# Output staged in the `wt` ring instead of in place in the `xt` ring, with the input reload, the store and the `wt` reuse wait reordered to match

A Trainium2 kernel in raw Bass, reviewed for correctness before it was run.

## The reference

~~~python
import numpy as np
import jax
import jax.numpy as jnp
def _softmax(x, axis=-1):
    return jax.nn.softmax(x, axis=axis)
def _gelu(x):
    return jax.nn.gelu(x, approximate=True)
def _silu(x):
    return jax.nn.silu(x)
def _sigmoid(x):
    return jax.nn.sigmoid(x)
def _layernorm(x, axis=-1, eps=1e-5):
    m = jnp.mean(x, axis=axis, keepdims=True)
    v = jnp.var(x, axis=axis, keepdims=True)
    return (x - m) / jnp.sqrt(v + eps)
def _scatter_add(tgt, idx, src, axis=0):
    return tgt.at[idx].add(src)
def _segment_sum(src, seg, n):
    return jax.ops.segment_sum(src, seg, n)
kernel_name = 'mk_conv_preact_d1_conv_nchw128_fff1d3'
def setup_inputs(seed: int = 0):
    np.random.seed(seed)
    _w = jnp.asarray
    def _rec_inputs():
        import jax
        import jax.numpy as jnp
        _gk = jax.random.key(seed)
        x = -0.0003972 + 0.9999 * jax.random.normal(jax.random.fold_in(_gk, 1), (64, 128, 64, 25), jnp.float32)
        return x
    x = _rec_inputs()
    def _L0_conv_setup():
        import jax, jax.numpy as jnp
        import numpy as np
        N_HEAD = 8
        key = jax.random.key(seed)
        ks = jax.random.split(key, 5)
        N, C, T, V = (64, 128, 64, 25)
        x = jax.random.normal(ks[0], (N, C, T, V), dtype=jnp.float32)
        Wa = jax.random.normal(ks[1], (C, C), dtype=jnp.float32) * (1.0 / np.sqrt(C))
        ba = jax.random.normal(ks[2], (C,), dtype=jnp.float32) * 0.01
        Wp = jax.random.normal(ks[3], (C, C), dtype=jnp.float32) * (1.0 / np.sqrt(C))
        bp = jax.random.normal(ks[4], (C,), dtype=jnp.float32) * 0.01
        temp = jnp.ones((N_HEAD, 1), dtype=jnp.float32)
        denom_bias = jnp.zeros((N_HEAD, 1, 1), dtype=jnp.float32)
        return {'x': x, 'Wa': Wa, 'ba': ba, 'Wp': Wp, 'bp': bp, 'temp': temp, 'denom_bias': denom_bias}
    _L0_conv_all = _L0_conv_setup()
    _L0_conv_in = {k: v for k, v in _L0_conv_all.items() if k in ('Wa', 'ba', 'Wp', 'bp', 'temp', 'denom_bias', )}
    del _L0_conv_all
    return {
        "x": x,
        "L0_conv_Wa": _L0_conv_in["Wa"],
        "L0_conv_ba": _L0_conv_in["ba"],
        "L0_conv_Wp": _L0_conv_in["Wp"],
        "L0_conv_bp": _L0_conv_in["bp"],
        "L0_conv_temp": _L0_conv_in["temp"],
        "L0_conv_denom_bias": _L0_conv_in["denom_bias"],
    }
def reference(x, L0_conv_Wa, L0_conv_ba, L0_conv_Wp, L0_conv_bp, L0_conv_temp, L0_conv_denom_bias):
    import jax
    import jax.numpy as jnp
    def _L0_conv_ref(x, Wa, ba, Wp, bp, temp, denom_bias):
        import jax, jax.numpy as jnp
        import numpy as np
        N_HEAD = 8
        N, C, T, V = x.shape
        H = N_HEAD
        hd = C // H
        res = x
        w = jnp.einsum('nctv,oc->notv', x, Wa) + ba[None, :, None, None]
        w = w.reshape(N, H, hd, T, V).transpose(0, 1, 3, 4, 2).reshape(N, H, T * V, hd)
        w_sq = w * w
        denom = jnp.maximum(jnp.cumsum(w_sq, axis=2), 1e-12)
        w_normed = w_sq / denom + denom_bias
        tmp = jnp.sum(w_normed, axis=-1) * temp
        Pi = jax.nn.softmax(tmp, axis=2)
        dots = jnp.cumsum(w_sq * Pi[..., None], axis=2) / (jnp.cumsum(Pi, axis=2) + 1e-08)[..., None]
        attn = 1.0 / (1.0 + dots)
        y = -(w * Pi[..., None]) * attn
        y = y.reshape(N, H, T, V, hd).transpose(0, 1, 4, 2, 3).reshape(N, C, T, V)
        y = jnp.einsum('nctv,oc->notv', y, Wp) + bp[None, :, None, None]
        y = y + res
        return jax.nn.relu(y)
    def _gn(v, G=32, eps=1e-5):
        B_, C_, H_, W_ = v.shape
        g = v.reshape(B_, G, C_ // G, H_, W_)
        m = jnp.mean(g, axis=(2, 3, 4), keepdims=True)
        s = jnp.var(g, axis=(2, 3, 4), keepdims=True)
        return ((g - m) / jnp.sqrt(s + eps)).reshape(v.shape)
    def _ln_c(v, eps=1e-6):
        m = jnp.mean(v, axis=1, keepdims=True)
        s = jnp.var(v, axis=1, keepdims=True)
        return (v - m) / jnp.sqrt(s + eps)
    def _ln_t(v, eps=1e-5):
        m = jnp.mean(v, axis=-1, keepdims=True)
        s = jnp.var(v, axis=-1, keepdims=True)
        return (v - m) / jnp.sqrt(s + eps)
    def _to_tokens(v):
        B_, C_, H_, W_ = v.shape
        return v.reshape(B_, C_, H_ * W_).transpose(0, 2, 1)
    def _from_tokens(t, like):
        B_, C_, H_, W_ = like.shape
        return t.transpose(0, 2, 1).reshape(B_, C_, H_, W_)
    x = x + _L0_conv_ref(_gn(x), L0_conv_Wa, L0_conv_ba, L0_conv_Wp, L0_conv_bp, L0_conv_temp, L0_conv_denom_bias)
    return x
_drawn_inputs = setup_inputs
def setup_inputs(seed=0):
    import zlib
    import numpy as np
    out = dict(_drawn_inputs(seed))
    spreads = {'L0_conv_temp': (1.0, 0.6), 'L0_conv_denom_bias': (0.0, 2.0)}
    factors = {'L0_conv_Wa': 25.622, 'L0_conv_ba': 200.0, 'L0_conv_Wp': 25.876, 'L0_conv_bp': 8.0}
    for name, (base, spread) in spreads.items():
        noise = np.random.default_rng([zlib.crc32(name.encode()), seed]).standard_normal(out[name].shape)
        drawn = base * np.exp(spread * noise) if base else spread * noise
        out[name] = jnp.asarray(drawn.astype(out[name].dtype))
    for name, factor in factors.items():
        out[name] = (out[name] * factor).astype(out[name].dtype)
    return out
~~~

## The kernel before

This version passed the check below.

~~~python
import concourse.bass as bass
from concourse import mybir
from contextlib import ExitStack
N, C, T, V = 64, 128, 64, 25
TV = T * V
HEADS, GROUPS = 8, 32
HD = C // HEADS
BATCH, QUARTERS, EIGHTHS, PARTS = 2, 4, 8, 3
Q, EI = TV // QUARTERS, TV // EIGHTHS
HALF = TV // 2
RING = 8
STAT, WIDE, HEAD, SOFT, SCAN, PROJ, STORE = 0, 1, 2, 4, 5, 6, 7
SLOTS = N + STORE
GN_EPS, CUM_EPS, DENOM_MIN = 1e-5, 1e-8, 1e-12
FLOOR = 2.0 ** -64
LN_SCALE = 2.0 ** -32
MATRICES = ["ident", "group4", "mean_spread", "before", "same", "same_eps", "first_eps", "shift"]
BANK = 512
def pieces(lo, hi):
    out = []
    while lo < hi:
        end = min(hi, (lo // BANK + 1) * BANK)
        out.append((lo, end))
        lo = end
    return out
def conv_preact(nc, x, wa_t, wp_t, chan, rows, mats, sel, pick, group32, out):
    f32, bf16 = mybir.dt.float32, mybir.dt.bfloat16
    ALU, ACT, AX = mybir.AluOpType, mybir.ActivationFunctionType, mybir.AxisListType
    x_v = x.rearrange("n c t v -> n c (t v)")
    out_v = out.rearrange("n c t v -> n c (t v)")
    with ExitStack() as ctx:
        def sb(name, shape, dtype=f32):
            return ctx.enter_context(nc.sbuf_tensor(name, shape, dtype))
        def sem(name):
            return ctx.enter_context(nc.semaphore(name))
        xt = [sb(f"x{i}", [C, TV]) for i in range(RING)]
        wt = [sb(f"w{i}", [C, TV]) for i in range(RING)]
        wsq1 = [sb(f"wsq1_{i}", [C, TV]) for i in range(RING)]
        wsq = [sb(f"wsq{i}", [C, TV]) for i in range(2)]
        cum = [sb(f"cum{i}", [C, TV]) for i in range(2)]
        wa_sb, wp_sb = sb("wa", [C, C]), sb("wp", [C, C])
        wa_scaled = [sb(f"wa_scaled{i}", [C, C]) for i in range(2)]
        residual = [sb(f"residual{i}", [C, C]) for i in range(RING)]
        m_sb = sb("mats", [C, len(MATRICES), C])
        mat = {name: m_sb[:, i, :] for i, name in enumerate(MATRICES)}
        sel_f = sb("sel_f", [PARTS * 32, 2 * BATCH, C])
        sel_sb = sb("sel", [PARTS * 32, 2 * BATCH, C], bf16)
        pick_sb = sb("pick", [C, 2 * BATCH, 32])
        headw = sb("headw", [C, 2 * BATCH, 32])
        group_sb = sb("group32", [C, GROUPS])
        chan_sb = sb("chan", [C, 3])
        rows_sb = sb("rows", [C, 2 + EIGHTHS])
        c_row = sb("c_row", [C, 1])
        eps_gn = sb("eps_gn", [C, 1])
        gsum = sb("gsum", [C, RING])
        negm = sb("negm", [C, RING])
        ssq = sb("ssq", [C, RING])
        lvar = sb("lvar", [C, RING])
        rstd = sb("rstd", [C, RING])
        rstd1 = sb("rstd1", [C, RING])
        nmr = sb("nmr", [C, RING])
        bias_w = sb("bias_w", [C, RING])
        bias_o = sb("bias_o", [C, RING])
        E = sb("E", [C, EI])
        Ef = sb("Ef", [C, EI + 1])
        D = sb("D", [C, EI])
        spread_f = sb("spread_f", [C, 2, EI])
        rest = sb("rest", [C, 2, EI])
        parts = sb("parts", [C, PARTS, 2 * EI], bf16)
        stack = [sb(f"stack{i}", [PARTS * 32, QUARTERS, 2 * EI], bf16) for i in range(2)]
        rho, Nr = spread_f[:, 0, :], spread_f[:, 1, :]
        qmax, qmax8, rmax, ebias, esum = (sb("qmax", [C, 1]), sb("qmax8", [C, EIGHTHS]), sb("rmax", [C, 1]),
                                          sb("ebias", [C, 1]), sb("esum", [C, 1]))
        sums = sb("sums", [C, 2])
        nrs = sb("nrs", [C, 1])
        units = [ctx.enter_context(nc.psum_tensor(f"unit{i}", [C, 2 * BANK], f32)) for i in range(3)]
        head_ps = ctx.enter_context(nc.psum_tensor("head_ps", [C, BANK], f32))
        stat_ps = ctx.enter_context(nc.psum_tensor("stat_ps", [C, BANK], f32))
        W_UNITS, O_UNIT, R_UNITS, N_UNITS = (0, 1), 2, (0, 1), (0, 1)
        consts_loaded, setup_dve = sem("consts_loaded"), sem("setup_dve")
        x_loaded = [sem(f"x_loaded{i}") for i in range(RING)]
        stored = [sem(f"stored{i}") for i in range(RING)]
        gsum_ps, gsum_done, mean_ps, negm_done = sem("gsum_ps"), sem("gsum_done"), sem("mean_ps"), sem("negm_done")
        ssq_done, var_ps, lvar_done, rstd_done = sem("ssq_done"), sem("var_ps"), sem("lvar_done"), sem("rstd_done")
        nmr_done, bias_o_done, bias_ps, bias_w_done = (sem("nmr_done"), sem("bias_o_done"), sem("bias_ps"),
                                                       sem("bias_w_done"))
        wa_scaled_done, rstd1_done, residual_done = sem("wa_scaled_done"), sem("rstd1_done"), sem("residual_done")
        w_ps, wsq_done, w_done = sem("w_ps"), sem("wsq_done"), sem("w_done")
        cum_done, clamp_done, lncum_done, rcum_done = (sem("cum_done"), sem("clamp_done"), sem("lncum_done"),
                                                       sem("rcum_done"))
        wsq1_done, ratio_done, head_done = sem("wsq1_done"), sem("ratio_done"), sem("head_done")
        qmax_done, qmax8_done, qmax_ps, rmax_done, ebias_done = (sem("qmax_done"), sem("qmax8_done"), sem("qmax_ps"),
                                                                 sem("rmax_done"), sem("ebias_done"))
        e_done, floor_done, sums_ps, sums_done, d_done = (sem("e_done"), sem("floor_done"), sem("sums_ps"),
                                                          sem("sums_done"), sem("d_done"))
        prev_done, nrs_done, neg_done, re_done, rho_done, q_done, n_done = (sem("prev_done"), sem("nrs_done"), sem("neg_done"), sem("re_done"),
                                                                  sem("rho_done"), sem("q_done"), sem("n_done"))
        hi_done, rest_done, mid_done, lo_done = sem("hi_done"), sem("rest_done"), sem("mid_done"), sem("lo_done")
        stacked = [sem("stacked0"), sem("stacked1")]
        pool_passed, sp_passed = sem("pool_passed"), sem("sp_passed")
        rho_ps, g_done, lng_done, rg_done = sem("rho_ps"), sem("g_done"), sem("lng_done"), sem("rg_done")
        n_ps, wn_done, y_done, o_ps, o_done = sem("n_ps"), sem("wn_done"), sem("y_done"), sem("o_ps"), sem("o_done")
        loads = [(wa_sb, wa_t), (wp_sb, wp_t), (m_sb, mats), (sel_f, sel), (pick_sb, pick), (group_sb, group32),
                 (chan_sb, chan), (rows_sb, rows)]
        SETUP = 16 * len(loads)
        def halves(h):
            return slice(h * HALF, (h + 1) * HALF)
        def run_slots(eng, slot, last_turn=N // RING):
            for k in range(RING):
                slot(k, 0, k, lambda lag, k=k: k - lag >= 0)
            with eng.Fori(1, last_turn) as turn:
                for u in range(RING):
                    slot(turn * RING + u, turn, u, lambda lag: True)
            for k in range(last_turn * RING, SLOTS):
                slot(k, k // RING, k % RING, lambda lag, k=k: k - lag < N)
        def batches(turn, u):
            return turn * (RING // BATCH) + ((u - SOFT) // BATCH + 1)
        def softmax_slot(u, there):
            return u % BATCH == 0 and there(SOFT)
        block = ctx.enter_context(nc.Block())
        @block.sync
        def _(sp):
            for t, src in loads:
                sp.dma_start(t[:], src).then_inc(consts_loaded, 16)
            for n in range(RING):
                sp.dma_start(xt[n][:, :], x_v[n, :, :]).then_inc(x_loaded[n], 16)
            def slot(k, turn, u, there):
                if there(STORE):
                    up = (u - STORE) % RING
                    sp.wait_ge(o_done, 2 * (k - STORE) + 2)
                    sp.dma_start(out_v[k - STORE, :, :], xt[up][:, :]).then_inc(stored[up], 16)
                    if not isinstance(k, int) or k + 1 < N:
                        sp.wait_ge(stored[up], 16 * (turn + (u - STORE) // RING + 1))
                        sp.dma_start(xt[up][:, :], x_v[k + 1, :, :]).then_inc(x_loaded[up], 16)
                if softmax_slot(u, there):
                    b1 = batches(turn, u)
                    at = (u // BATCH) % 2
                    if there(STORE):
                        sp.wait_ge(n_ps, 2 * (k - STORE) + 2)
                        sp.sem_inc(sp_passed, 1)
                    for p, done in enumerate((hi_done, mid_done, lo_done)):
                        sp.wait_ge(done, b1)
                        sp.sem_inc(sp_passed, 1)
                        for j in range(QUARTERS):
                            sp.dma_start(stack[at][32 * p:32 * p + 32, j, :],
                                         parts[32 * j:32 * j + 32, p, :]).then_inc(stacked[at], 16)
            run_slots(sp, slot, N // RING - 1)
            for u in range(RING):
                sp.wait_ge(stored[u], 16 * (N // RING))
        @block.tensor
        def _(pe):
            pe.wait_ge(consts_loaded, SETUP)
            pe.wait_ge(setup_dve, 4)
            def slot(k, turn, u, there):
                softmax = softmax_slot(u, there)
                b1 = batches(turn, u)
                def spread(lag, which, done_sem, unit_of, free):
                    s, at = (u - lag) % BATCH, ((u - lag + SOFT) // BATCH) % 2
                    rows_done = QUARTERS * PARTS * 16
                    pe.wait_ge(stacked[at], rows_done * (turn * (RING // BATCH // 2) + ((u - lag) // BATCH // 2 + 1)))
                    for h in range(2):
                        free(h)
                        for odd in range(2):
                            for j in (2 * h, 2 * h + 1):
                                start = (2 * (j % 2) + odd) * EI
                                for lo, hi in pieces(start, start + EI):
                                    src = which * EI + lo - start
                                    last = nc.tensor.matmul(units[unit_of[h]][:, lo:hi],
                                                            sel_sb[:, odd * BATCH + s, :],
                                                            stack[at][:, j, src:src + hi - lo], start=True,
                                                            stop=True, skip_group_check=True)
                        last.then_inc(done_sem, 1)
                def spread_n():
                    def free(h):
                        pe.wait_ge(g_done, 2 * (k - SCAN) + h + 1)
                    spread(SCAN, 1, n_ps, N_UNITS, free)
                def spread_rho():
                    def free(h):
                        if there(WIDE):
                            pe.wait_ge(w_done, 2 * (k - WIDE) + h + 1)
                        else:
                            pe.wait_ge(wn_done, 2 * (k - SCAN - 1) + h + 1)
                    spread(SCAN, 0, rho_ps, R_UNITS, free)
                def wide(h):
                    if h == 0:
                        pe.wait_ge(wa_scaled_done, k - WIDE + 1)
                    if True:
                        if there(SCAN + 1):
                            pe.wait_ge(wn_done, 2 * (k - SCAN - 1) + h + 1)
                        elif there(HEAD):
                            pe.wait_ge(w_done, 2 * (k - HEAD) + h + 1)
                        for lo, hi in pieces(0, HALF):
                            last = nc.tensor.matmul(units[W_UNITS[h]][:, lo:hi], wa_scaled[(u - WIDE) % 2][:, :],
                                                    xt[(u - WIDE) % RING][:, h * HALF + lo:h * HALF + hi],
                                                    start=True, stop=True)
                        last.then_inc(w_ps, 1)
                def project(h):
                    up = (u - PROJ) % RING
                    if h == 0:
                        pe.wait_ge(residual_done, k - PROJ + 1)
                    if h == 1 or there(PROJ + 1):
                        pe.wait_ge(o_done, 2 * (k - PROJ) + h)
                    cuts = pieces(0, HALF)
                    for lo, hi in cuts:
                        nc.tensor.matmul(units[O_UNIT][:, lo:hi], residual[up][:, :],
                                         xt[up][:, h * HALF + lo:h * HALF + hi], start=True, stop=False)
                    if h == 0:
                        pe.wait_ge(y_done, k - PROJ + 1)
                    for lo, hi in cuts:
                        last = nc.tensor.matmul(units[O_UNIT][:, lo:hi], wp_sb[:, :],
                                                wt[up][:, h * HALF + lo:h * HALF + hi], start=False, stop=True)
                    last.then_inc(o_ps, 1)
                def heads():
                    s = (u - HEAD) % BATCH
                    pe.wait_ge(ratio_done, k - HEAD + 1)
                    if s == 0 and there(SOFT):
                        pe.wait_ge(sums_done, b1)
                        pe.wait_ge(prev_done, b1)
                    for odd in range(2):
                        for j in range(QUARTERS):
                            at = (2 * j + odd) * EI
                            last = nc.tensor.matmul(head_ps[32 * j:32 * j + 32, 0:EI],
                                                    headw[:, odd * BATCH + s, :],
                                                    cum[(u - HEAD) % 2][:, at:at + EI],
                                                    start=(s == 0 and odd == 0), stop=(s == BATCH - 1 and odd == 1),
                                                    skip_group_check=True)
                    last.then_inc(head_done, 1)
                def row_max():
                    pe.wait_ge(qmax8_done, b1)
                    nc.tensor.matmul(head_ps[:, EI:EI + EIGHTHS], mat["same"], qmax8[:, :], start=True, stop=True,
                                     skip_group_check=True).then_inc(qmax_ps, 1)
                def row_sums():
                    pe.wait_ge(floor_done, b1)
                    col = head_ps[:, Q:Q + 1]
                    nc.tensor.matmul(col, mat["before"], esum[:, :], start=True, stop=False, skip_group_check=True)
                    nc.tensor.matmul(col, mat["same_eps"], esum[:, :], start=False, stop=True, skip_group_check=True)
                    nc.tensor.matmul(head_ps[:, Q + 1:Q + 2], mat["same"], esum[:, :], start=True, stop=True,
                                     skip_group_check=True)
                    col = head_ps[:, Q + 2:Q + 3]
                    nc.tensor.matmul(col, mat["shift"], Ef[:, EI:EI + 1], start=True, stop=False,
                                     skip_group_check=True)
                    nc.tensor.matmul(col, mat["first_eps"], esum[:, :], start=False, stop=True,
                                     skip_group_check=True).then_inc(sums_ps, 1)
                def group_sums():
                    pe.wait_ge(x_loaded[u], (turn + 1) * 16)
                    if there(STAT + 1):
                        pe.wait_ge(bias_w_done, k)
                    for j in range(QUARTERS):
                        last = nc.tensor.matmul(stat_ps[32 * j:32 * j + 32, 0:Q], group_sb[:, :],
                                                xt[u][:, j * Q:(j + 1) * Q], start=True, stop=True,
                                                skip_group_check=True)
                    last.then_inc(gsum_ps, 1)
                def group_mean():
                    pe.wait_ge(gsum_done, k + 1)
                    nc.tensor.matmul(stat_ps[:, Q:Q + 1], mat["mean_spread"], gsum[:, u:u + 1], start=True,
                                     stop=True, skip_group_check=True).then_inc(mean_ps, 1)
                def group_var():
                    pe.wait_ge(ssq_done, k + 1)
                    nc.tensor.matmul(stat_ps[:, Q + 1:Q + 2], mat["group4"], ssq[:, u:u + 1], start=True,
                                     stop=True, skip_group_check=True).then_inc(var_ps, 1)
                def bias():
                    pe.wait_ge(nmr_done, k + 1)
                    nc.tensor.matmul(stat_ps[:, Q + 2:Q + 3], wa_sb[:, :], nmr[:, u:u + 1], start=True, stop=True,
                                     skip_group_check=True).then_inc(bias_ps, 1)
                if there(STAT):
                    group_sums()
                if there(WIDE):
                    wide(0)
                if there(STAT):
                    group_mean()
                if there(WIDE):
                    wide(1)
                if softmax:
                    row_max()
                if there(PROJ):
                    project(0)
                if there(SCAN):
                    spread_rho()
                if there(STAT):
                    group_var()
                if there(PROJ):
                    project(1)
                if softmax:
                    row_sums()
                if there(STAT):
                    bias()
                if there(HEAD):
                    heads()
                if there(SCAN):
                    spread_n()
            run_slots(pe, slot)
        @block.scalar
        def _(act):
            act.preload_act_table_set("natural_log_exp_and_others")
            act.wait_ge(setup_dve, 4)
            def slot(k, turn, u, there):
                b1 = batches(turn, u)
                m, um = k - WIDE, (u - WIDE) % RING
                c = cum[(u - WIDE) % 2]
                g = wsq1[(u - SCAN) % RING]
                if there(WIDE):
                    act.wait_ge(bias_w_done, m + 1)
                    if there(WIDE + 2):
                        act.wait_ge(ratio_done, m - 1)
                    if there(PROJ + 1):
                        act.wait_ge(o_ps, 2 * (k - PROJ - 1) + 2)
                    for h in range(2):
                        act.wait_ge(w_ps, 2 * m + h + 1)
                        ps = units[W_UNITS[h]][:, 0:HALF]
                        act.activation(wsq[um % 2][:, halves(h)], ps, ACT.Square,
                                       bias=bias_w[:, um:um + 1]).then_inc(wsq_done, 1)
                        act.activation(wt[um][:, halves(h)], ps, ACT.Identity,
                                       bias=bias_w[:, um:um + 1]).then_inc(w_done, 1)
                if softmax_slot(u, there):
                    act.wait_ge(ebias_done, b1)
                    act.activation(E[:, :], head_ps[:, 0:EI], ACT.Exp, bias=ebias[:, :],
                                   accum_out=esum[:, :]).then_inc(e_done, 1)
                if there(STAT):
                    act.wait_ge(negm_done, k + 1)
                    act.activation(wsq1[u][:, :], xt[u][:, :], ACT.Square, bias=negm[:, u:u + 1],
                                   accum_out=ssq[:, u:u + 1]).then_inc(ssq_done, 1)
                if there(WIDE):
                    act.wait_ge(clamp_done, m + 1)
                    act.activation(c[:, :], c[:, :], ACT.Ln).then_inc(lncum_done, 1)
                if there(STAT):
                    act.wait_ge(var_ps, k + 1)
                    act.activation(lvar[:, u:u + 1], stat_ps[:, Q + 1:Q + 2], ACT.Ln, bias=eps_gn[:, :],
                                   scale=1.0 / (C // GROUPS * TV)).then_inc(lvar_done, 1)
                    act.wait_ge(lvar_done, k + 1)
                    act.activation(rstd[:, u:u + 1], lvar[:, u:u + 1], ACT.Exp, scale=-0.5).then_inc(rstd_done, 1)
                if there(WIDE):
                    act.wait_ge(lncum_done, m + 1)
                    act.activation(c[:, :], c[:, :], ACT.Exp, scale=-1.0).then_inc(rcum_done, 1)
                if there(SCAN):
                    act.wait_ge(g_done, 2 * (k - SCAN) + 2)
                    act.activation(g[:, :], g[:, :], ACT.Ln, scale=LN_SCALE).then_inc(lng_done, 1)
                    act.wait_ge(lng_done, k - SCAN + 1)
                    act.activation(g[:, :], g[:, :], ACT.Exp, scale=-1.0).then_inc(rg_done, 1)
            run_slots(act, slot)
        @block.gpsimd
        def _(pool):
            pool.wait_ge(consts_loaded, SETUP)
            def slot(k, turn, u, there):
                b1 = batches(turn, u)
                if there(PROJ):
                    um = (u - PROJ) % RING
                    pool.wait_ge(rg_done, k - PROJ + 1)
                    pool.wait_ge(wn_done, 2 * (k - PROJ) + 2)
                    pool.tensor_tensor(wt[um][:, :], wt[um][:, :], wsq1[um][:, :], ALU.mult).then_inc(y_done, 1)
                if there(HEAD):
                    c, q = cum[(u - HEAD) % 2], wsq[(u - HEAD) % 2]
                    pool.wait_ge(rcum_done, k - HEAD + 1)
                    pool.tensor_tensor(c[:, :], c[:, :], q[:, :], ALU.mult).then_inc(ratio_done, 1)
                if there(WIDE):
                    um = (u - WIDE) % RING
                    pool.wait_ge(wsq_done, 2 * (k - WIDE) + 2)
                    pool.sem_inc(pool_passed, 1)
                    pool.tensor_scalar(wsq1[um][:, :], wsq[um % 2][:, :], 1.0, 1.0, ALU.add,
                                       ALU.mult).then_inc(wsq1_done, 1)
                if there(STAT):
                    pool.wait_ge(rstd_done, k + 1)
                    pool.sem_inc(pool_passed, 1)
                    pool.tensor_scalar(wa_scaled[u % 2][:, :], wa_sb[:, :], rstd[:, u:u + 1], 1.0, ALU.mult,
                                       ALU.mult).then_inc(wa_scaled_done, 1)
                    pool.tensor_scalar(rstd1[:, u:u + 1], rstd[:, u:u + 1], 1.0, 1.0, ALU.add,
                                       ALU.mult).then_inc(rstd1_done, 1)
                    pool.wait_ge(rstd1_done, k + 1)
                    pool.sem_inc(pool_passed, 1)
                    pool.tensor_scalar(residual[u][:, :], mat["ident"], rstd1[:, u:u + 1], 1.0, ALU.mult,
                                       ALU.mult).then_inc(residual_done, 1)
                if softmax_slot(u, there):
                    both = spread_f[:, :, :].rearrange("p a b -> p (a b)")
                    left = rest[:, :, :].rearrange("p a b -> p (a b)")
                    pool.wait_ge(hi_done, b1)
                    pool.tensor_tensor(left, both, parts[:, 0, :], ALU.subtract).then_inc(rest_done, 1)
                    pool.wait_ge(mid_done, b1)
                    pool.tensor_tensor(parts[:, 2, :], left, parts[:, 1, :], ALU.subtract).then_inc(lo_done, 1)
            run_slots(pool, slot)
        @block.vector
        def _(dve):
            dve.wait_ge(consts_loaded, SETUP)
            dve.memset(eps_gn[:, :], GN_EPS).then_inc(setup_dve, 1)
            dve.tensor_copy(sel_sb[:, :, :], sel_f[:, :, :]).then_inc(setup_dve, 1)
            dve.tensor_scalar(headw[:, :, :], pick_sb[:, :, :], chan_sb[:, 2:3], None, ALU.mult).then_inc(setup_dve, 1)
            dve.tensor_scalar(c_row[:, :], rows_sb[:, 1:2], float(HD), rows_sb[:, 0:1], ALU.mult,
                              ALU.mult).then_inc(setup_dve, 1)
            dve.wait_ge(setup_dve, 4)
            def slot(k, turn, u, there):
                softmax = softmax_slot(u, there)
                b1 = batches(turn, u)
                both = spread_f[:, :, :].rearrange("p a b -> p (a b)")
                left = rest[:, :, :].rearrange("p a b -> p (a b)")
                c = cum[(u - WIDE) % 2]
                def project(h, lag):
                    up = (u - lag) % RING
                    dve.wait_ge(o_ps, 2 * (k - lag) + h + 1)
                    x_half = xt[up][:, halves(h)]
                    dve.scalar_tensor_tensor(out=x_half, in0=units[O_UNIT][:, 0:HALF], scalar=bias_o[:, up:up + 1],
                                             in1=x_half, op0=ALU.add, op1=ALU.max).then_inc(o_done, 1)
                def times_n(h):
                    um = (u - SCAN) % RING
                    dve.wait_ge(n_ps, 2 * (k - SCAN) + h + 1)
                    dve.tensor_tensor(wt[um][:, halves(h)], units[N_UNITS[h]][:, 0:HALF], wt[um][:, halves(h)],
                                      ALU.mult).then_inc(wn_done, 1)
                def running_sum(h):
                    q = wsq[(u - WIDE) % 2]
                    dve.wait_ge(wsq_done, 2 * (k - WIDE) + h + 1)
                    if h:
                        dve.wait_ge(cum_done, 2 * (k - WIDE) + 1)
                    elif there(WIDE + 2):
                        dve.wait_ge(head_done, k - WIDE - 1)
                    dve.tensor_tensor_scan(c[:, halves(h)], q[:, halves(h)], q[:, halves(h)],
                                           c[:, HALF - 1:HALF] if h else 0.0, ALU.add,
                                           ALU.bypass).then_inc(cum_done, 1)
                def clamp():
                    dve.wait_ge(cum_done, 2 * (k - WIDE) + 2)
                    dve.tensor_scalar(c[:, :], c[:, :], DENOM_MIN, None, ALU.max).then_inc(clamp_done, 1)
                def scan(h):
                    m, g = k - SCAN, wsq1[(u - SCAN) % RING]
                    if h == 0:
                        dve.wait_ge(wsq1_done, m + 1)
                    dve.wait_ge(rho_ps, 2 * m + h + 1)
                    if h:
                        dve.wait_ge(g_done, 2 * m + 1)
                    dve.tensor_tensor_scan(g[:, halves(h)], units[R_UNITS[h]][:, 0:HALF], g[:, halves(h)],
                                           g[:, HALF - 1:HALF] if h else 1.0, ALU.mult, ALU.add).then_inc(g_done, 1)
                def group_sum():
                    dve.wait_ge(gsum_ps, k + 1)
                    dve.reduce_sum(gsum[:, u:u + 1], stat_ps[:, 0:Q], axis=AX.X).then_inc(gsum_done, 1)
                def group_mean():
                    dve.wait_ge(mean_ps, k + 1)
                    dve.tensor_scalar(negm[:, u:u + 1], stat_ps[:, Q:Q + 1], -1.0 / (C // GROUPS * TV), None,
                                      ALU.mult).then_inc(negm_done, 1)
                def shifts():
                    dve.wait_ge(rstd_done, k + 1)
                    dve.tensor_tensor(nmr[:, u:u + 1], negm[:, u:u + 1], rstd[:, u:u + 1], ALU.mult).then_inc(nmr_done, 1)
                    dve.wait_ge(nmr_done, k + 1)
                    dve.tensor_tensor(bias_o[:, u:u + 1], nmr[:, u:u + 1], chan_sb[:, 1:2],
                                      ALU.add).then_inc(bias_o_done, 1)
                def bias_of_w():
                    dve.wait_ge(bias_ps, k + 1)
                    dve.tensor_tensor(bias_w[:, u:u + 1], stat_ps[:, Q + 2:Q + 3], chan_sb[:, 0:1],
                                      ALU.add).then_inc(bias_w_done, 1)
                def soft_max():
                    dve.wait_ge(head_done, b1 * BATCH)
                    dve.reduce_max(qmax[:, :], head_ps[:, 0:EI], axis=AX.X).then_inc(qmax_done, 1)
                    dve.wait_ge(qmax_done, b1)
                    dve.tensor_scalar(qmax8[:, :], rows_sb[:, 2:2 + EIGHTHS], qmax[:, :], None,
                                      ALU.mult).then_inc(qmax8_done, 1)
                def soft_bias():
                    dve.wait_ge(qmax_ps, b1)
                    dve.reduce_max(rmax[:, :], head_ps[:, EI:EI + EIGHTHS], axis=AX.X).then_inc(rmax_done, 1)
                    dve.wait_ge(rmax_done, b1)
                    dve.scalar_tensor_tensor(out=ebias[:, :], in0=rmax[:, :], scalar=c_row[:, :], in1=c_row[:, :],
                                             op0=ALU.add, op1=ALU.subtract, reverse1=True).then_inc(ebias_done, 1)
                def soft_floor():
                    dve.wait_ge(e_done, b1)
                    dve.tensor_scalar(Ef[:, 1:EI + 1], E[:, :], FLOOR, None, ALU.max).then_inc(floor_done, 1)
                def soft_reciprocal():
                    dve.wait_ge(floor_done, b1)
                    dve.reciprocal(rho, Ef[:, 1:EI + 1]).then_inc(re_done, 1)
                    dve.tensor_scalar(Nr, E[:, :], 1.0 / FLOOR, 1.0, ALU.mult, ALU.min).then_inc(q_done, 1)
                def soft_sums():
                    dve.wait_ge(sums_ps, b1)
                    dve.tensor_copy(sums[:, :], head_ps[:, Q:Q + 2]).then_inc(sums_done, 1)
                    dve.tensor_copy(Ef[:, 0:1], head_ps[:, Q + 2:Q + 3]).then_inc(prev_done, 1)
                    dve.wait_ge(sums_done, b1)
                    dve.reciprocal(nrs[:, :], sums[:, 1:2]).then_inc(nrs_done, 1)
                    dve.tensor_tensor_scan(D[:, :], E[:, :], E[:, :], sums[:, 0:1], ALU.add,
                                           ALU.bypass).then_inc(d_done, 1)
                    dve.wait_ge(nrs_done, b1)
                    dve.tensor_scalar(nrs[:, :], nrs[:, :], -LN_SCALE, None, ALU.mult).then_inc(neg_done, 1)
                    dve.wait_ge(prev_done, b1)
                    dve.wait_ge(re_done, b1)
                    dve.tensor_tensor(rho, Ef[:, 0:EI], rho, ALU.mult).then_inc(rho_done, 1)
                    dve.wait_ge(neg_done, b1)
                    dve.wait_ge(d_done, b1)
                    dve.wait_ge(q_done, b1)
                    dve.scalar_tensor_tensor(out=Nr, in0=Nr, scalar=nrs[:, :], in1=D[:, :], op0=ALU.mult,
                                             op1=ALU.mult).then_inc(n_done, 1)
                def soft_hi():
                    dve.wait_ge(rho_done, b1)
                    dve.wait_ge(n_done, b1)
                    if there(SOFT + BATCH):
                        wait_parts(turn, u)
                    dve.tensor_copy(parts[:, 0, :], both).then_inc(hi_done, 1)
                def soft_mid():
                    dve.wait_ge(rest_done, b1)
                    dve.tensor_copy(parts[:, 1, :], left).then_inc(mid_done, 1)
                def wait_parts(turn, u):
                    last = (u // BATCH - 1) % 2
                    n = turn * (RING // BATCH // 2) + ((u - SOFT - BATCH) // BATCH // 2 + 1)
                    dve.wait_ge(stacked[last], QUARTERS * PARTS * 16 * n)
                if there(STAT):
                    group_sum()
                if softmax:
                    soft_max()
                if there(STORE):
                    project(1, STORE)
                if there(STAT):
                    group_mean()
                if there(WIDE):
                    running_sum(0)
                if softmax:
                    soft_bias()
                if there(WIDE):
                    running_sum(1)
                    clamp()
                if there(PROJ):
                    project(0, PROJ)
                if there(SCAN):
                    scan(0)
                    scan(1)
                if softmax:
                    soft_floor()
                    soft_reciprocal()
                if there(STAT):
                    shifts()
                if softmax:
                    soft_sums()
                    soft_hi()
                    soft_mid()
                if there(STAT):
                    bias_of_w()
                if there(SCAN):
                    times_n(0)
                    times_n(1)
            run_slots(dve, slot)
def kernel(**inputs):
    import numpy as np
    import concourse.bacc as bacc
    from concourse.bass_utils import run_bass_kernel_spmd
    f = np.float32
    c = np.arange(C)
    eighth, sample, head = c // (HEADS * BATCH), c // HEADS % BATCH, c % HEADS
    same = (sample[:, None] == sample) & (head[:, None] == head)
    made = {
        "ident": c[:, None] == c,
        "group4": c[:, None] // 4 == c // 4,
        "mean_spread": c[:, None] % 32 == c // 4,
        "before": same & (eighth[:, None] < eighth),
        "same": same,
        "same_eps": same * CUM_EPS,
        "first_eps": (same & (eighth[None, :] == 0)) * CUM_EPS,
        "shift": c[:, None] + HEADS * BATCH == c,
    }
    mats = np.stack([made[n].astype(f) for n in MATRICES], axis=1)
    r = np.arange(32)
    sel = np.zeros((PARTS * 32, 2 * BATCH, C), f)
    pick = np.zeros((C, 2 * BATCH, 32), f)
    for odd in range(2):
        for s in range(BATCH):
            mine = (r // (HEADS * BATCH) == odd) & (r // HEADS % BATCH == s)
            row_of = mine & (r % HEADS == c[:, None] // HD)
            pick[:, odd * BATCH + s, :] = row_of
            sel[:, odd * BATCH + s, :] = np.tile(row_of.T, (PARTS, 1))
    group32 = (c[:, None] // 4 == np.arange(GROUPS)).astype(f)
    temp = np.asarray(inputs["L0_conv_temp"]).reshape(HEADS)
    denom_bias = np.asarray(inputs["L0_conv_denom_bias"]).reshape(HEADS)
    chan = np.stack([np.asarray(inputs["L0_conv_ba"]), np.asarray(inputs["L0_conv_bp"]), np.repeat(temp, HD)], axis=1)
    rows = np.concatenate([np.tile(temp, C // HEADS)[:, None], np.tile(denom_bias, C // HEADS)[:, None],
                           (eighth[:, None] == np.arange(EIGHTHS)).astype(f)], axis=1)
    arrays = {
        "x": np.asarray(inputs["x"]),
        "wa_t": np.ascontiguousarray(np.asarray(inputs["L0_conv_Wa"]).T),
        "wp_t": np.ascontiguousarray(np.asarray(inputs["L0_conv_Wp"]).T),
        "chan": np.ascontiguousarray(chan), "rows": np.ascontiguousarray(rows), "mats": np.ascontiguousarray(mats),
        "sel": sel, "pick": pick, "group32": group32,
    }
    nc = bacc.Bacc("TRN2", target_bir_lowering=False, num_devices=1)
    args = [nc.dram_tensor(f"in_{n}", a.shape, mybir.dt.from_np(a.dtype), kind="ExternalInput").ap() for n, a in arrays.items()]
    args.append(nc.dram_tensor("out", (N, C, T, V), mybir.dt.float32, kind="ExternalOutput").ap())
    conv_preact(nc, *args)
    r = run_bass_kernel_spmd(nc, [{f"in_{n}": a for n, a in arrays.items()}], core_ids=[0])
    return r.results[0]["out"]
~~~

## The change

The final add-and-max now writes its result into the sample's `wt` buffer, which is free once the projection matmuls have read it, instead of overwriting `xt`. An `xt` buffer can then be reloaded as soon as the DVE has finished with it, so the sync engine no longer sits through each store's completion before it issues the next load. In exchange ScalarE waits on `stored` before it refills a `wt` buffer, in place of its earlier wait on `o_ps`.

~~~diff
--- before.py
+++ after.py
@@ -127,12 +127,11 @@
             def slot(k, turn, u, there):
                 if there(STORE):
                     up = (u - STORE) % RING
                     sp.wait_ge(o_done, 2 * (k - STORE) + 2)
-                    sp.dma_start(out_v[k - STORE, :, :], xt[up][:, :]).then_inc(stored[up], 16)
                     if not isinstance(k, int) or k + 1 < N:
-                        sp.wait_ge(stored[up], 16 * (turn + (u - STORE) // RING + 1))
                         sp.dma_start(xt[up][:, :], x_v[k + 1, :, :]).then_inc(x_loaded[up], 16)
+                    sp.dma_start(out_v[k - STORE, :, :], wt[up][:, :]).then_inc(stored[up], 16)
                 if softmax_slot(u, there):
                     b1 = batches(turn, u)
                     at = (u // BATCH) % 2
                     if there(STORE):
@@ -301,10 +300,10 @@
                 if there(WIDE):
                     act.wait_ge(bias_w_done, m + 1)
                     if there(WIDE + 2):
                         act.wait_ge(ratio_done, m - 1)
-                    if there(PROJ + 1):
-                        act.wait_ge(o_ps, 2 * (k - PROJ - 1) + 2)
+                    if there(WIDE + RING):
+                        act.wait_ge(stored[um], 16 * (turn + (u - WIDE) // RING))
                     for h in range(2):
                         act.wait_ge(w_ps, 2 * m + h + 1)
                         ps = units[W_UNITS[h]][:, 0:HALF]
                         act.activation(wsq[um % 2][:, halves(h)], ps, ACT.Square,
@@ -393,11 +392,11 @@
                 c = cum[(u - WIDE) % 2]
                 def project(h, lag):
                     up = (u - lag) % RING
                     dve.wait_ge(o_ps, 2 * (k - lag) + h + 1)
-                    x_half = xt[up][:, halves(h)]
-                    dve.scalar_tensor_tensor(out=x_half, in0=units[O_UNIT][:, 0:HALF], scalar=bias_o[:, up:up + 1],
-                                             in1=x_half, op0=ALU.add, op1=ALU.max).then_inc(o_done, 1)
+                    dve.scalar_tensor_tensor(out=wt[up][:, halves(h)], in0=units[O_UNIT][:, 0:HALF],
+                                             scalar=bias_o[:, up:up + 1], in1=xt[up][:, halves(h)], op0=ALU.add,
+                                             op1=ALU.max).then_inc(o_done, 1)
                 def times_n(h):
                     um = (u - SCAN) % RING
                     dve.wait_ge(n_ps, 2 * (k - SCAN) + h + 1)
                     dve.tensor_tensor(wt[um][:, halves(h)], units[N_UNITS[h]][:, 0:HALF], wt[um][:, halves(h)],
~~~

## The check

The check is the build for the chip, then a run in the instruction-level simulator with its race detector on. The run must end, and the outputs must be finite and agree with the reference within bounds. The ways it can end:

A. it passes
B. a data race: two accesses to the same memory (SBUF, PSUM or DRAM) that nothing orders, a PSUM bank conflict among them
C. a semaphore race: a wait that different increments can meet, or an increment or clear that is not ordered with a wait and can change what the wait sees
D. deadlock or hang: instructions wait on each other for ever, whether the build finds the cycle, the simulator stops, or the run times out
E. NaN or inf turns up in an output or on the way
F. wrong values: finite, but they differ from the reference by more than the check allows
G. a read of memory that was never written or still holds another tile's data, or an access out of bounds
H. the build refuses the kernel: no space, an operand or instruction that the hardware rules do not allow, or a check of the builder such as low-precision accumulation
I. the chip stops the program with an error

## The review, before the run

**Reload of `xt[up]`.** The load of sample k+1 replaces sample k-7, and it now follows only `sp.wait_ge(o_done, 2 * (k - STORE) + 2)`.
- The DVE reads of both halves carry `o_done`.
- PE's `group_sums`, `wide` and `project` reads precede `o_ps`, on which the DVE waits.
- ScalarE's Square read reaches PE through `ssq_done` in `group_var`.

All readers are therefore ordered. Nothing stores from `xt` any more, so dropping the wait on `stored` is legitimate.

**DVE write into `wt[up]`.** Half h is written after `o_ps` reaches 2(k-lag)+h+1. That count comes from the last matmul of `project(h)`, which reads only half h of `wt`, so writing half 0 while `project(1)` reads half 1 is disjoint. Pool's `y` write precedes it through `y_done`, then PE, then `o_ps`.

**Store.** It reads `wt[(u-7)%8]` after both halves are done. One wait now covers two DMAs, the load and then the store. SP issues in order, so the wait holds for the store too. Elsewhere the code puts `sp.sem_inc(sp_passed, 1)` between a wait and a group of DMAs, and here it does not. This is the place that deserves the least trust.

**Reuse of `wt[um]`.** Sample m = k-1 replaces sample k-9, and ScalarE waits for `16 * (turn + (u - WIDE) // RING)`.
- Turn t, u=0: um=7 and the value is 16(t-1). The earlier occupants are 7, 15, …, 8t-9, which is t-1 stores.
- u≥1: the value is 16t, for occupants u-1, …, 8(t-1)+u-1, which is t stores.
- In the loop `there` is always true, so k=8 waits for 0. That is met at once, and `wt[7]` has no earlier occupant.
- Tail k=64: it waits for `stored[7]` ≥ 112, and samples 7 to 55 make seven stores.

The counts are exact in the peeled slots and in the loop.

**What the removed `o_ps` wait also covered.** ScalarE's STAT Square uses `wsq1[u]` as scratch, and Pool's `y` for sample k-8 last read that buffer. The new wait reaches only sample k-9, so another chain must cover k-8.
- `y_done` for k-8 is awaited by PE's `project(0)` in slot k-2.
- Its `o_ps` is awaited by the DVE's `project(1, STORE)` in slot k-1.
- `bias_of_w` follows in that DVE slot and raises `bias_w_done` to k.
- ScalarE awaits exactly that with `act.wait_ge(bias_w_done, m + 1)`, before the Square.

The order survives. The same chain, continued through `rstd_done`, protects `residual[u]` from Pool's rewrite. `wsq` is still held by `ratio_done`.

**Semaphores.** Each `stored[u]` gets 8 × 16 = 128, as the final wait asks. The next store on a semaphore cannot be issued before ScalarE has seen the earlier one, because ScalarE's write of `wt` precedes `o_done` for that sample. `x_loaded[u]` likewise has one load outstanding. No wait can be met by a mixture of two DMAs.

**Deadlock.** ScalarE slot k needs the store issued in SP slot k-2. That store needs the DVE's early `project(1, STORE)` in slot k-2 and PE's slot k-3. SP issues it before its own softmax waits of slot k-2, and earlier SP slots wait only on work of slots up to k-3. PE slot k waits on ScalarE slot k, which adds no backward edge.

**PSUM.** No matmul target or PSUM wait changed. ScalarE's reads of units 0 and 1 are still bracketed by `w_ps` and `w_done`. Its reads of `stat_ps` and `head_ps` keep their waits.

**Numerics, shapes and operands.** The formula max(psum + `bias_o`, x) is the same and only the destination moved. `wt` and `xt` are both fp32 [128, 1600]. The DVE instruction still has one PSUM tensor input and one SBUF tensor input, both starting at partition 0. No SBUF was added, and every `wt` byte that is stored was written by the two halves.

Chances: A 80, B 8, C 3, D 4, E 0, F 2, G 1, H 2, I 0.

Forecast: A

## The result

The version passed the check.

## Which parts matter

Each of these was run through the same check:

- the change without its part at lines 131 to 135 (from `sp.dma_start(out_v[k - STORE, :, :], xt[up][:, :]).then_inc(stored[up]`) of the kernel before: gave wrong values ("output 0 (64, 128, 64, 25): relative error 4.494e-01 (under 2e-2 is asked for); farthest at (39, 26, 0, 0): 2.3083457946777344 for 15.26207447052002")
- the change without its part at lines 305 to 306 (from `if there(PROJ + 1):`) of the kernel before: passed the check
- the change without its part at lines 397 to 399 (from `x_half = xt[up][:, halves(h)]`) of the kernel before: gave wrong values ("output 0 (64, 128, 64, 25): relative error 1.000e+00 (under 2e-2 is asked for); farthest at (39, 26, 0, 0): 0.15919876098632812 for 15.26207447052002")

## Why

The change moves one buffer's role, and its parts had to move together. The two failing partial runs show this for the DVE and sync parts.

**Destination and store.** The DVE now writes `out=wt[up][:, halves(h)]` and the sync engine stores `wt[up][:, :]`.
- With the sync part left out, the store still reads `xt`, which no longer receives the result. Relative error was 4.494e-01, with 2.3083457946777344 where 15.26207447052002 was due. That fits a stored copy of the raw input.
- With the DVE part left out, the store reads `wt` while the result goes to `xt`. The error was 1.000e+00, with 0.15919876098632812 at the same place. That fits the projection's input left in `wt`.

Both failures are a producer and a consumer naming different buffers, not a race.

**Reload of `xt`.** The load of sample k+1 replaces sample k-7 and follows `sp.wait_ge(o_done, 2 * (k - STORE) + 2)`. That count includes both DVE halves. The DVE waited on `o_ps`, so PE's reads of `xt` are finished. ScalarE's Square read is behind `ssq_done`, which PE awaited earlier. The store no longer reads `xt`, so the old wait on `stored` before the load has nothing left to protect.

**DVE write into `wt`.** Half h is written after `dve.wait_ge(o_ps, 2 * (k - lag) + h + 1)`, raised by the last matmul that reads that half. `project(1)` does not start before half 0's `o_done` (`pe.wait_ge(o_done, 2 * (k - PROJ) + h)` with h = 1), and it reads only the other half of `wt`.

**Reuse of `wt`.** ScalarE at slot k fills the buffer of sample k-9, whose store is issued in SP slot k-2. The line `act.wait_ge(stored[um], 16 * (turn + (u - WIDE) // RING))` counts exactly. At k=8 it asks for 0. At k=9 it asks for 16, the store of sample 0. At k=64 it asks for 112, the stores of samples 7, 15, …, 55. A value 16 higher would wait for a store of the sample about to be produced, which would be a deadlock (not run).

**The run without the ScalarE part passed.** That run kept the old `o_ps` wait, which does not cover the store's read of `wt`. So within this check, with the old wait in place, the new wait is not needed. A second chain in the code can explain that.
- PE runs `group_sums` before `wide(0)` in slot k. `group_sums` waits for the load of sample k, which SP issues in slot k-1, after the store of k-9, on the same queue.
- At k=64 no such load exists. SP's softmax copies in slot 62 follow the store of sample 55, and PE waits for them through `stacked` in slot 63.

In each case ScalarE's write comes after a later DMA of the same queue has completed. Whether the race detector counts queue order is not settled by the run.

**What the old `o_ps` wait also gave.** `wsq1[u]` must not be rewritten before Pool's multiply for k-8. That is covered by `y_done`, `o_ps`, DVE program order and `bias_w_done`. The full version passing without the old wait agrees with this.

## On a chip

The shipped version waits for full multiples of 16 on `stored` before `wt` is refilled, which is the completion signal that the Trainium skill, "DMA: Bandwidth & Descriptors", asks for. The variant without that wait, which keeps the old `o_ps` wait, would rest on queue order for the store's read; the same page says a later completion on one engine's queue guarantees that earlier reads, though not earlier writes, are finished there, and no chip run is shown for either version.

## The review in hindsight

The forecast of A was right. The deciding step was to ask what else the deleted `o_ps` wait had covered and to rebuild the `wsq1` order through `y_done`, `o_ps` and `bias_w_done`, together with exact counts for `stored` at both ends of the loop.

One question was left unasked, though the forecast did not depend on it. The section on reuse of `wt[um]` checked the counts of the new wait but did not ask whether anything else orders that write. The run with the old `o_ps` wait in place of the new one passed. The chain through SP's later loads and the `x_loaded` wait in `group_sums` was there to be read.

The place named as least trusted, one `o_done` wait ahead of two DMAs with no `sem_inc` between, caused no trouble in the check.

## What to carry to other kernels

When a result moves to another buffer, change the producer, the store and the reuse wait as one unit: here leaving out either the write or the store side gave wrong values rather than a race. When a wait is deleted, list every buffer it protected, not only the one it names, and find another chain for each. A passing run without a wait does not prove that the wait is idle on a chip; where a DMA still reads a buffer, its full completion semaphore is the order that the skill page supports.
